# Expert-retrieval units of the tower kernel: dot products, scaling and summation rearranged across the Vector, Scalar and Tensor engines

A Trainium2 kernel in raw Bass, reviewed for correctness before it was run.

## The reference

~~~python
import numpy as np
import jax
import jax.numpy as jnp
def _softmax(x, axis=-1):
    return jax.nn.softmax(x, axis=axis)
def _gelu(x):
    return jax.nn.gelu(x, approximate=True)
def _silu(x):
    return jax.nn.silu(x)
def _sigmoid(x):
    return jax.nn.sigmoid(x)
def _layernorm(x, axis=-1, eps=1e-05):
    m = jnp.mean(x, axis=axis, keepdims=True)
    v = jnp.var(x, axis=axis, keepdims=True)
    return (x - m) / jnp.sqrt(v + eps)
def _scatter_add(tgt, idx, src, axis=0):
    return tgt.at[idx].add(src)
def _segment_sum(src, seg, n):
    return jax.ops.segment_sum(src, seg, n)
kernel_name = 'mk_audio_tower_d2_tok_audfeat512_r4_1dc763'
def setup_inputs(seed: int=0):
    np.random.seed(seed)
    _w = jnp.asarray
    def _rec_inputs():
        import jax
        import jax.numpy as jnp
        _rk = jax.random.key(seed)
        x = -0.0003702 + 0.999946 * jax.random.normal(jax.random.fold_in(_rk, 1), (64, 256, 64), jnp.float32)
        return x
    x = _rec_inputs()
    def _L0_tok_setup():
        import jax, jax.numpy as jnp
        import numpy as np
        CONTEXT_LEN = 3
        SUBSAMPLING = 3
        key = jax.random.key(seed)
        k1, k2, k3 = jax.random.split(key, 3)
        B, T, D = (32, 500, 64)
        OUT = 128
        x = jax.random.normal(k1, (B, T, D), dtype=jnp.float32)
        weight = jax.random.normal(k2, (OUT, D * CONTEXT_LEN), dtype=jnp.float32)
        weight = weight * (1.0 / np.sqrt(D * CONTEXT_LEN * OUT).astype(np.float32))
        bias = jax.random.normal(k3, (1, OUT), dtype=jnp.float32)
        return {'x': x, 'weight': weight, 'bias': bias}
    _L0_tok_all = _L0_tok_setup()
    _L0_tok_in = {k: v for k, v in _L0_tok_all.items() if k in ('weight', 'bias')}
    del _L0_tok_all
    def _L0_attn_setup():
        import jax, jax.numpy as jnp
        import numpy as np
        import math
        D_MODEL = 128
        key = jax.random.key(seed)
        k1, k2, k3 = jax.random.split(key, 3)
        X = jax.random.normal(k1, (4, 2048, D_MODEL), dtype=jnp.float32)
        s = 1.0 / math.sqrt(D_MODEL)
        W_v = jax.random.uniform(k2, (D_MODEL, D_MODEL), dtype=jnp.float32, minval=-s, maxval=s)
        W_theta = jax.random.uniform(k3, (D_MODEL, D_MODEL), dtype=jnp.float32, minval=-s, maxval=s)
        return {'X': X, 'W_v': W_v, 'W_theta': W_theta}
    _L0_attn_all = _L0_attn_setup()
    _L0_attn_in = {k: v for k, v in _L0_attn_all.items() if k in ('W_v', 'W_theta')}
    del _L0_attn_all
    def _L0_ffn_setup():
        import jax, jax.numpy as jnp
        import numpy as np
        import math
        D_MODEL = 128
        N_EXPERTS = 128
        TOP_K = 8
        N_HEADS = 8
        D_KEYS = 128
        HALF = D_KEYS // 2
        N_BATCH, T_SEQ = (2, 512)
        key = jax.random.key(seed)
        k1, k2, k3, k4, k5, k6 = jax.random.split(key, 6)
        queries = jax.random.normal(k1, (N_BATCH, T_SEQ, D_MODEL), dtype=jnp.float32)
        bound_q = 1.0 / math.sqrt(D_MODEL)
        Wq = jax.random.uniform(k2, (N_HEADS * D_KEYS, D_MODEL), minval=-bound_q, maxval=bound_q, dtype=jnp.float32)
        bq = jax.random.uniform(k3, (N_HEADS * D_KEYS,), minval=-bound_q, maxval=bound_q, dtype=jnp.float32)
        bound_k = 1.0 / math.sqrt(HALF)
        keys = jax.random.uniform(k4, (N_HEADS, 2, N_EXPERTS, HALF), minval=-bound_k, maxval=bound_k, dtype=jnp.float32)
        std = D_MODEL ** (-0.5)
        w_down_embed = std * jax.random.normal(k5, (N_EXPERTS * N_EXPERTS, D_MODEL), dtype=jnp.float32)
        w_up_embed = std * jax.random.normal(k6, (N_EXPERTS * N_EXPERTS, D_MODEL), dtype=jnp.float32)
        return {'queries': queries, 'Wq': Wq, 'bq': bq, 'keys': keys, 'w_down_embed': w_down_embed, 'w_up_embed': w_up_embed}
    _L0_ffn_all = _L0_ffn_setup()
    _L0_ffn_in = {k: v for k, v in _L0_ffn_all.items() if k in ('Wq', 'bq', 'keys', 'w_down_embed', 'w_up_embed')}
    del _L0_ffn_all
    def _L1_attn_setup():
        import jax, jax.numpy as jnp
        import numpy as np
        EPS = 0.001
        HEADS = 8
        DIM_HEAD = 64
        def _causal_linear_attn_bucket1(q, k, v):
            d = q.shape[-1]
            q = jax.nn.softmax(q, axis=-1) * d ** (-0.5)
            k = jnp.exp(k)
            k_cumsum = jnp.cumsum(k, axis=2)
            context = jnp.cumsum(k[..., :, None] * v[..., None, :], axis=2)
            D_inv = 1.0 / jnp.clip(jnp.einsum('bhnd,bhnd->bhn', k_cumsum, q), EPS, None)
            attn = jnp.einsum('bhnd,bhnde,bhn->bhne', q, context, D_inv)
            return attn
        key = jax.random.key(seed)
        ks = jax.random.split(key, 6)
        b, t, qd = (2, 512, 128)
        inner = HEADS * DIM_HEAD
        x = jax.random.normal(ks[0], (b, t, qd), dtype=jnp.float32)
        scale = 0.02
        Wq = scale * jax.random.normal(ks[1], (qd, inner), dtype=jnp.float32)
        Wk = scale * jax.random.normal(ks[2], (qd, inner), dtype=jnp.float32)
        Wv = scale * jax.random.normal(ks[3], (qd, inner), dtype=jnp.float32)
        Wo = scale * jax.random.normal(ks[4], (inner, qd), dtype=jnp.float32)
        bo = jnp.zeros((qd,), dtype=jnp.float32)
        return {'x': x, 'Wq': Wq, 'Wk': Wk, 'Wv': Wv, 'Wo': Wo, 'bo': bo}
    _L1_attn_all = _L1_attn_setup()
    _L1_attn_in = {k: v for k, v in _L1_attn_all.items() if k in ('Wq', 'Wk', 'Wv', 'Wo', 'bo')}
    del _L1_attn_all
    def _L1_ffn_setup():
        import jax, jax.numpy as jnp
        import numpy as np
        B, S, D = (32, 128, 128)
        E, H, O, K = (8, 512, 128, 2)
        key = jax.random.key(seed)
        ks = jax.random.split(key, 5)
        sc = lambda k, shape, scale: jax.random.normal(k, shape, jnp.float32) * scale
        return {'x': sc(ks[0], (B, S, D), 1.0), 'attn_w': sc(ks[1], (D, 1), 0.05), 'attn_b': jnp.zeros((1,), jnp.float32), 'gate_w': sc(ks[2], (D, E), 0.05), 'gate_b': jnp.zeros((E,), jnp.float32), 'w1': sc(ks[3], (E, D, H), 0.02), 'b1': jnp.zeros((E, H), jnp.float32), 'w2': sc(ks[4], (E, H, O), 0.02), 'b2': jnp.zeros((E, O), jnp.float32)}
    _L1_ffn_all = _L1_ffn_setup()
    _L1_ffn_in = {k: v for k, v in _L1_ffn_all.items() if k in ('attn_w', 'attn_b', 'gate_w', 'gate_b', 'w1', 'b1', 'w2', 'b2')}
    del _L1_ffn_all
    return {'x': x, 'L0_tok_weight': _L0_tok_in['weight'], 'L0_tok_bias': _L0_tok_in['bias'], 'L0_attn_W_v': _L0_attn_in['W_v'], 'L0_attn_W_theta': _L0_attn_in['W_theta'], 'L0_ffn_Wq': _L0_ffn_in['Wq'], 'L0_ffn_bq': _L0_ffn_in['bq'], 'L0_ffn_keys': _L0_ffn_in['keys'], 'L0_ffn_w_down_embed': _L0_ffn_in['w_down_embed'], 'L0_ffn_w_up_embed': _L0_ffn_in['w_up_embed'], 'L1_attn_Wq': _L1_attn_in['Wq'], 'L1_attn_Wk': _L1_attn_in['Wk'], 'L1_attn_Wv': _L1_attn_in['Wv'], 'L1_attn_Wo': _L1_attn_in['Wo'], 'L1_attn_bo': _L1_attn_in['bo'], 'L1_ffn_attn_w': _L1_ffn_in['attn_w'], 'L1_ffn_attn_b': _L1_ffn_in['attn_b'], 'L1_ffn_gate_w': _L1_ffn_in['gate_w'], 'L1_ffn_gate_b': _L1_ffn_in['gate_b'], 'L1_ffn_w1': _L1_ffn_in['w1'], 'L1_ffn_b1': _L1_ffn_in['b1'], 'L1_ffn_w2': _L1_ffn_in['w2'], 'L1_ffn_b2': _L1_ffn_in['b2']}
def reference(x, L0_tok_weight, L0_tok_bias, L0_attn_W_v, L0_attn_W_theta, L0_ffn_Wq, L0_ffn_bq, L0_ffn_keys, L0_ffn_w_down_embed, L0_ffn_w_up_embed, L1_attn_Wq, L1_attn_Wk, L1_attn_Wv, L1_attn_Wo, L1_attn_bo, L1_ffn_attn_w, L1_ffn_attn_b, L1_ffn_gate_w, L1_ffn_gate_b, L1_ffn_w1, L1_ffn_b1, L1_ffn_w2, L1_ffn_b2):
    import jax
    import jax.numpy as jnp
    def _L0_tok_ref(x, weight, bias):
        import jax, jax.numpy as jnp
        import numpy as np
        CONTEXT_LEN = 3
        SUBSAMPLING = 3
        B, T, D = x.shape
        l = CONTEXT_LEN
        N = T - l + 1
        spliced = jnp.concatenate([x[:, i:i + N, :] for i in range(l)], axis=-1)
        spliced = spliced[:, ::SUBSAMPLING, :]
        return jnp.einsum('bnk,ok->bno', spliced, weight) + bias[0]
    def _L0_attn_ref(X, W_v, W_theta):
        import jax, jax.numpy as jnp
        import numpy as np
        import math
        D_MODEL = 128
        n = X.shape[1]
        d = X.shape[2]
        XW_v = X @ W_v.T
        theta_X = X @ W_theta.T
        first_term = jnp.mean(XW_v, axis=1, keepdims=True)
        kv = jnp.einsum('bnd,bne->bde', theta_X, XW_v)
        second_term = X @ kv / (n * math.sqrt(d))
        return first_term + second_term
    def _L0_ffn_ref(queries, Wq, bq, keys, w_down_embed, w_up_embed):
        import jax, jax.numpy as jnp
        import numpy as np
        import math
        D_MODEL = 128
        N_EXPERTS = 128
        TOP_K = 8
        N_HEADS = 8
        D_KEYS = 128
        HALF = D_KEYS // 2
        N_BATCH, T_SEQ = (2, 512)
        N, T, D = queries.shape
        H, E, K = (N_HEADS, N_EXPERTS, TOP_K)
        q_tok = queries.reshape(-1, D)
        qh = q_tok @ Wq.T + bq
        qh = qh.reshape(-1, H, 2, HALF)
        sub_scores = jnp.einsum('nhcf,hcef->nhce', qh, keys)
        s, idx = jax.lax.top_k(sub_scores, K)
        all_scores = (s[:, :, 0, :, None] + s[:, :, 1, None, :]).reshape(-1, H, K * K)
        all_idx = (idx[:, :, 0, :, None] * E + idx[:, :, 1, None, :]).reshape(-1, H, K * K)
        best_s, best_pos = jax.lax.top_k(all_scores, K)
        indices = jnp.take_along_axis(all_idx, best_pos, axis=-1)
        w_down = w_down_embed[indices]
        w_up = w_up_embed[indices]
        x = jnp.einsum('nd,nhkd->nhk', q_tok, w_down)
        x = jax.nn.gelu(x)
        vals = x * jax.nn.softmax(best_s, axis=-1)
        out = jnp.einsum('nhk,nhkd->nd', vals, w_up)
        return out.reshape(N, T, D)
    def _L1_attn_ref(x, Wq, Wk, Wv, Wo, bo):
        import jax, jax.numpy as jnp
        import numpy as np
        EPS = 0.001
        HEADS = 8
        DIM_HEAD = 64
        def _causal_linear_attn_bucket1(q, k, v):
            d = q.shape[-1]
            q = jax.nn.softmax(q, axis=-1) * d ** (-0.5)
            k = jnp.exp(k)
            k_cumsum = jnp.cumsum(k, axis=2)
            context = jnp.cumsum(k[..., :, None] * v[..., None, :], axis=2)
            D_inv = 1.0 / jnp.clip(jnp.einsum('bhnd,bhnd->bhn', k_cumsum, q), EPS, None)
            attn = jnp.einsum('bhnd,bhnde,bhn->bhne', q, context, D_inv)
            return attn
        b, t, _ = x.shape
        q = x @ Wq
        k = x @ Wk
        v = x @ Wv
        split = lambda z: z.reshape(b, t, HEADS, DIM_HEAD).transpose(0, 2, 1, 3)
        q, k, v = (split(q), split(k), split(v))
        attn = _causal_linear_attn_bucket1(q, k, v)
        attn = attn.transpose(0, 2, 1, 3).reshape(b, t, HEADS * DIM_HEAD)
        return attn @ Wo + bo
    def _L1_ffn_ref(x, attn_w, attn_b, gate_w, gate_b, w1, b1, w2, b2):
        import jax, jax.numpy as jnp
        import numpy as np
        B, S, D = (32, 128, 128)
        E, H, O, K = (8, 512, 128, 2)
        scores = x @ attn_w + attn_b
        aw = jax.nn.softmax(scores, axis=1)
        pooled = jnp.sum(x * aw, axis=1)
        gates = jax.nn.softmax(pooled @ gate_w + gate_b, axis=-1)
        _, idx = jax.lax.top_k(gates, K)
        mask = jnp.sum(jax.nn.one_hot(idx, E, dtype=gates.dtype), axis=-2)
        g = gates * mask
        g = g / (jnp.sum(g, axis=-1, keepdims=True) + 1e-09)
        h = jax.nn.gelu(jnp.einsum('bsd,edh->ebsh', x, w1) + b1[:, None, None, :], approximate=False)
        eo = jax.nn.gelu(jnp.einsum('ebsh,eho->ebso', h, w2) + b2[:, None, None, :], approximate=False)
        return jnp.einsum('ebso,be->bso', eo, g)
    h = _L0_tok_ref(x, L0_tok_weight, L0_tok_bias)
    h = h + _L0_attn_ref(_layernorm(h, axis=-1), L0_attn_W_v, L0_attn_W_theta)
    h = h + _L0_ffn_ref(_layernorm(h, axis=-1), L0_ffn_Wq, L0_ffn_bq, L0_ffn_keys, L0_ffn_w_down_embed, L0_ffn_w_up_embed)
    h = h + _L1_attn_ref(_layernorm(h, axis=-1), L1_attn_Wq, L1_attn_Wk, L1_attn_Wv, L1_attn_Wo, L1_attn_bo)
    h = h + _L1_ffn_ref(_layernorm(h, axis=-1), L1_ffn_attn_w, L1_ffn_attn_b, L1_ffn_gate_w, L1_ffn_gate_b, L1_ffn_w1, L1_ffn_b1, L1_ffn_w2, L1_ffn_b2)
    return h
_drawn_inputs = setup_inputs
def setup_inputs(seed=0):
    import zlib
    import numpy as np
    out = dict(_drawn_inputs(seed))
    spreads = {'L1_attn_bo': (0.0, 0.1),
     'L1_ffn_gate_b': (0.0, 0.8),
     'L1_ffn_b1': (0.0, 0.8),
     'L1_ffn_b2': (0.0, 0.278)}
    factors = {'L0_ffn_bq': 3.468,
     'L1_attn_Wq': 8.0,
     'L1_attn_Wk': 8.0,
     'L1_ffn_attn_w': 8.0,
     'L1_ffn_gate_w': 3.295,
     'L1_ffn_w1': 3.634,
     'L1_ffn_w2': 3.327}
    for name, (base, spread) in spreads.items():
        noise = np.random.default_rng([zlib.crc32(name.encode()), seed]).standard_normal(out[name].shape)
        drawn = base * np.exp(spread * noise) if base else spread * noise
        out[name] = jnp.asarray(drawn.astype(out[name].dtype))
    for name, factor in factors.items():
        out[name] = (out[name] * factor).astype(out[name].dtype)
    return out
~~~

## The kernel before

This version passed the check below.

Parts that the change does not touch are left out, as marked.

~~~python
from contextlib import ExitStack
import concourse.bass as bass
from concourse import mybir
F32 = mybir.dt.float32
BF16 = mybir.dt.bfloat16
I32 = mybir.dt.int32
U32 = mybir.dt.uint32
ALU = mybir.AluOpType
ACT = mybir.ActivationFunctionType
AX = mybir.AxisListType
B, FRAMES, FEAT = 64, 256, 64
CTX = 3
N = 85
D = 128
KIN = CTX * FEAT // 2
HEADS, EXP, TOPK = 8, 128, 8
ROW = 2 * D
LH, LD = 8, 64
E, HID = 8, 512
HB = HID // D
LN_EPS = 1e-5
CLIP = 1e-3
DEN_EPS = 1e-9
NB = 3
GROUPS = B // NB
REST = B - GROUPS * NB
GT = NB * N
UNITS = 4
UR = HEADS * TOPK // UNITS
QSUM = 384
MAGIC = 0x5F3759DF
NEWTON = 3
EO = 4
USES = 3 * E
def tower(nc, xg, xl, tok_w, tok_b, wv_t, wth_t, pq_w, pq_b, pkeys, table, aq, ak, av, ao, abo,
          pool_w, pool_b, gate_w, gate_b, w1, b1, w2, b2, out, out_last):
    ctx = ExitStack()
    with ctx:
        def sb(name, shape, dt=F32):
            return ctx.enter_context(nc.sbuf_tensor(name, shape, dt))
        def bank(name):
            return ctx.enter_context(nc.psum_tensor(name, [128, 512], F32))
        def sem(name):
            return ctx.enter_context(nc.semaphore(name))
# ... lines 45 to 146 left out
        S = [bank("bank_s0"), bank("bank_s1")]
        U = bank("bank_u")
        Q = bank("bank_q")
        G = [bank("bank_l0"), bank("bank_l1")]
        X = [bank("bank_x0"), bank("bank_x1")]
# ... lines 152 to 177 left out
        t_dve = sem("t_dve")
        t_q = sem("t_q")
        t_qt_ps = sem("t_qt_ps")
        t_qt = sem("t_qt")
        t_qrep = sem("t_qrep")
        t_kept = sem("t_kept")
        t_sc_ps = sem("t_sc_ps")
        t_sc = sem("t_sc")
        t_idx = sem("t_idx")
        t_es = sem("t_es")
        t_ee = sem("t_ee")
        gathered = [sem(f"gathered{u}") for u in range(UNITS)]
        u_arg = sem("u_arg")
        u_th = sem("u_th")
        u_v = sem("u_v")
        u_up = sem("u_up")
        u_sum = sem("u_sum")
        t_red = sem("t_red")
        t_h2 = sem("t_h2")
        unpacked = sem("unpacked")
        l_dve = sem("l_dve")
        l_z2 = sem("l_z2")
        l_z2t_ps = sem("l_z2t_ps")
        l_z2t = sem("l_z2t")
        l_q_ps = sem("l_q_ps")
# ... lines 203 to 240 left out
        EARLY = 5 * 16
        LATE = 14 * 16
        NCONST = 11
# ... lines 244 to 251 left out
        def uses_between(lo, hi):
            return list(enumerate(uses))[place["hidden", lo, 0]:place["hidden", hi, 0] if hi < E else USES]
        def first(v):
            return isinstance(v, int) and v <= 0
        def batches(g):
# ... lines 257 to 259 left out
        class Chain:
# ... lines 261 to 268 left out
            def wait(self, back=0):
                self.eng.wait_ge(self.s, self.base + (self.n - back))
            def end(self):
                assert self.n == self.per, (self.s, self.n, self.per)
        def run_steps(eng, step):
# ... lines 274 to 283 left out
        def _(sp):
# ... lines 285 to 322 left out
            for dst, src in ((ring[:, 0, 0:4, :], pq_w), (ring[:, 0, 4:8, :], pkeys)):
                sp.dma_start(dst.rearrange("p a b -> p (a b)"), src).then_inc(loaded, 16)
            sp.dma_start(ring[:, 1, 0, 0:HEADS], pq_b).then_inc(loaded, 16)
            for dst, src in ((wv_s[:], wv_t), (wth_s[:], wth_t)):
                sp.dma_start(dst, src).then_inc(loaded, 16)
# ... lines 328 to 355 left out
        def _(pool):
            pool.memset(ident[:], 0.0).then_inc(pool_order, 1)
            pool.memset(ones[:], 1.0).then_inc(consts, 1)
            pool.memset(mean_col[:], 1.0 / N).then_inc(consts, 1)
# ... lines 360 to 378 left out
            pool.memset(halves[LD:D, 1:2], 1.0).then_inc(consts, 1)
            def gather(t, j, rows, first):
                pool.wait_ge(t_idx, t + 1)
                for u in range(UNITS):
                    if not first:
                        pool.wait_ge(u_sum, (t - 1) * UNITS + (u + 1))
                    pool.sem_inc(carried)
                    for k in range(UR):
# ... lines 387 to 395 left out
        def _(pe):
# ... lines 397 to 407 left out
            def a_gram_of(g, nb):
# ... lines 409 to 413 left out
                for b in range(nb):
                    ins = pe.transpose(S[1][:, b * N:b * N + N], z0[:, b, :], ident[0:N, 0:N])
                ins.then_inc(a_gram_ps, 1)
            def a_values(g, nb):
# ... lines 418 to 432 left out
                ins.then_inc(a_out_ps, 1)
            def t_turn(t, rows):
                pe.wait_ge(t_q, t + 1)
                pe.transpose(qtp[:, 0:rows], q_s[0:rows, :], ident[0:rows, 0:rows]).then_inc(t_qt_ps, 1)
            def t_scores(t, rows):
                pe.wait_ge(t_qt, t + 1)
                for c in range(4):
                    if c >= 2:
                        pe.wait_ge(t_sc, t * 4 + (c - 1))
                    cols = slice(c * 512, c * 512 + 512)
                    mm(S[c % 2][0:rows, :], qt_s[:, 0:rows], ck[:, cols], start=True, stop=False)
                    mm(S[c % 2][0:rows, :], ones3[:, 0:rows], cb3[:, cols], start=False, stop=True).then_inc(t_sc_ps, 1)
            def unit_sum(t, u, rows):
                pe.wait_ge(u_up, t * UNITS + (u + 1))
                if u == 0 and not first(t):
                    pe.wait_ge(t_red, t)
                for c in range(UR // 4):
                    ins = mm(U[0:rows, :], ident[0:rows, 0:rows], ring[0:rows, u, 4 * c:4 * c + 4, D:ROW],
                             start=(u == 0 and c == 0), stop=(u == UNITS - 1 and c == UR // 4 - 1))
                ins.then_inc(u_sum, 1)
            def l_turn(g, nb):
                pe.wait_ge(l_z2, g + 1)
                if not first(g):
                    pe.wait_ge(r_gb, g)
                for b in range(nb):
                    ins = pe.transpose(G[0][:, b * N:b * N + N], z2[:, b, :], ident[0:N, 0:N])
                ins.then_inc(l_z2t_ps, 1)
            def l_queries(g, nb, bs):
                for b in bs:
                    if b == 0:
                        pe.wait_ge(l_z2t, g + 1)
                    if b == 2:
                        pe.wait_ge(l_qs, batches(g) + 1)
                    if b < nb:
                        mm(G[(b + 1) % 2][0:N, :], z2t[:, b * N:b * N + N], aq_s[:], start=True, stop=True).then_inc(l_q_ps, 1)
            def l_keys(g, nb, half):
                n = nb * N
                if nb == NB or half == 1:
                    pe.wait_ge(l_qs, batches(g) + (2 + half if nb == NB else 1))
                for m in range(2):
                    w = ak_s[:, (2 * half + m) * D:(2 * half + m + 1) * D]
                    ins = mm(G[half][:, m * n:m * n + n], w, z2t[:, 0:n], start=True, stop=True)
                ins.then_inc(l_k_ps, 1)
            def l_values(g, nb):
                for b in range(nb):
                    if b < 2:
                        pe.wait_ge(l_k, g * 2 + (b + 1))
                    else:
                        pe.wait_ge(l_v, batches(g) + 1)
                    mm(G[b % 2][0:N, :], z2t[:, b * N:b * N + N], av_s[:], start=True, stop=True).then_inc(l_v_ps, 1)
            def l_queries_turn(g, nb):
                for b in range(nb):
                    if b == 0:
                        pe.wait_ge(l_v, batches(g) + 2) if nb == NB else pe.wait_ge(l_k, g * 2 + 2)
                    elif b == 1:
                        pe.wait_ge(l_v, batches(g) + 3)
# ... lines 489 to 524 left out
            def l_out(g, nb):
                for b in range(nb):
                    if b < 2:
                        pe.wait_ge(l_a, 2 * batches(g) + (2 * nb - 1 + (b if nb == NB else 1)))
                    else:
                        pe.wait_ge(l_at, batches(g) + 1)
# ... lines 531 to 534 left out
                for b in range(nb):
                    pe.wait_ge(l_at, batches(g) + (max(b, 1) + 1 if nb == NB else 1))
                    o = G[1][0:N, b * D:b * D + D]
                    for m in range(HB):
# ... lines 539 to 592 left out
            for c in range(4):
                pe.wait_ge(setup_ck, c + 1)
                for i in range(4):
                    half, h = c // 2, (c % 2) * 4 + i
                    r = slice(half * 64, half * 64 + 64)
                    ins = mm((G + X)[c][0:1, i * EXP:i * EXP + EXP], bq_r[r, h:h + 1], ky_r[r, h, :], start=True, stop=True)
                ins.then_inc(setup_ps, 1)
# ... lines 600 to 606 left out
            t_scores(0, N)
            pe.wait_ge(setup_dve, 4)
            def step(s, nxt, cur, att, moe):
                t0 = s * 2 - 1
                rows = 128 if cur == NB else N
                if moe:
                    spread_gates(s - 2, moe)
                if cur == NB:
                    t_turn(t0 + 1, 128)
                    t_scores(t0 + 1, 128)
                if moe:
                    experts(s - 2, moe, 1, 2)
                if cur == NB:
                    unit_sum(t0, 0, 128)
                if moe:
                    experts(s - 2, moe, 2, 3)
                if nxt:
                    a_tokens(s + 1, nxt)
                if moe:
                    experts(s - 2, moe, 3, 4)
                if cur == NB:
                    unit_sum(t0, 1, 128)
                if att:
                    if isinstance(s, int) and s == 1:
                        pe.wait_ge(late_loaded, LATE - 16)
                    l_turn(s - 1, att)
                    l_queries(s - 1, att, (0, 1))
                if moe:
                    experts(s - 2, moe, 4, 5)
                if att:
                    l_queries(s - 1, att, (2,))
                    l_keys(s - 1, att, 0)
                if nxt:
                    a_gram_of(s + 1, nxt)
                if cur == NB:
                    unit_sum(t0, 2, 128)
                if nxt:
                    a_values(s + 1, nxt)
                    a_kv_of(s + 1, nxt)
                    a_out(s + 1, nxt)
                if att:
                    l_keys(s - 1, att, 1)
                    l_values(s - 1, att)
                    l_queries_turn(s - 1, att)
                if att:
                    l_scores(s - 1, att, 0)
                if nxt:
                    t_turn(t0 + 2, 128)
                if att:
                    l_weighted(s - 1, 0)
                if nxt:
                    t_scores(t0 + 2, 128)
                if att == NB:
                    l_scores(s - 1, att, 1)
                if cur == NB:
                    unit_sum(t0, 3, 128)
                if att == NB:
                    l_weighted(s - 1, 1)
                    l_scores(s - 1, att, 2)
                if moe:
                    experts(s - 2, moe, 5, 6)
                if att == NB:
                    l_weighted(s - 1, 2)
                if cur:
                    unit_sum(t0 + 1, 0, rows)
                if moe:
                    experts(s - 2, moe, 6, 7)
                if att:
                    l_out(s - 1, att)
                if moe:
                    experts(s - 2, moe, 7, E)
                if cur:
                    unit_sum(t0 + 1, 1, rows)
                if att:
                    l_turn_out(s - 1, att)
                if cur:
                    unit_sum(t0 + 1, 2, rows)
                if att:
                    route(s - 1, att)
                    experts(s - 1, att, 0, 1)
                if cur:
                    unit_sum(t0 + 1, 3, rows)
            run_steps(pe, step)
        @block.scalar
        def _(act):
            def copy(o, i, scale=1.0):
                return act.activation(o, i, ACT.Copy, scale=scale)
            def a_rows(g, nb):
                act.wait_ge(a_tok, g + 1)
                copy(h0[:, 0:nb, :].rearrange("p b d -> p (b d)"), S[0][0:N, 0:nb * D]).then_inc(a_h0, 1)
            def a_gram_of(g, nb):
                act.wait_ge(a_gram_ps, g + 1)
                copy(gram[:, 0:nb, :].rearrange("p b d -> p (b d)"), S[0][:, 0:nb * D])
                copy(zmean[:, 0:nb], S[1][:, NB * N:NB * N + nb])
                copy(z0t[:, 0:nb, :].rearrange("p b n -> p (b n)"), S[1][:, 0:nb * N]).then_inc(a_gram, 1)
            def a_kv_of(g, nb):
# ... lines 703 to 706 left out
                copy(kv[:, 0:nb, :].rearrange("p b d -> p (b d)"), S[0][:, 0:nb * D],
                     scale=1.0 / (N * float(D) ** 0.5)).then_inc(a_kv, 1)
            def t_turn(t, j, rows):
                act.wait_ge(t_q, t + 1)
                act.wait_ge(t_qt_ps, t + 1)
                copy(qt_s[:, 0:rows], qtp[:, 0:rows]).then_inc(t_qt, 1)
                copy(qrep[0:rows, j, :], q_s[0:rows, :]).then_inc(t_qrep, 1)
            def t_keep(t, j, rows):
                if not isinstance(t, int) or t >= 2:
                    act.wait_ge(t_h2, t - 1)
                copy(hres[0:rows, j, :], h1p[0:rows, j, :]).then_inc(t_kept, 1)
            def t_scores(t, rows):
                if not first(t):
                    act.wait_ge(t_idx, t)
                for c in range(4):
                    act.wait_ge(t_sc_ps, t * 4 + (c + 1))
                    copy(sc[0:rows, 4 * c:4 * c + 4, :].rearrange("p a b -> p (a b)"), S[c % 2][0:rows, :]).then_inc(t_sc, 1)
            def t_soft(t, rows):
                act.wait_ge(t_es, t + 1)
                act.activation(es[0:rows, :, :], es[0:rows, :, :], ACT.Exp).then_inc(t_ee, 1)
            def unit_gelu(t, u, rows):
                act.wait_ge(u_arg, t * UNITS + (u + 1))
                act.activation(th[0:rows, :], xu[0:rows, :], ACT.Gelu_apprx_tanh).then_inc(u_th, 1)
            def unit_scale(t, u, rows):
                act.wait_ge(u_v, t * UNITS + (u + 1))
                for k in range(UR):
                    up = ring[0:rows, u, k, D:ROW]
                    ins = act.activation(up, up, ACT.Copy, scale=vu[0:rows, u, k:k + 1])
                ins.then_inc(u_up, 1)
            def l_turn(g, nb):
                n = nb * N
                act.wait_ge(l_z2t_ps, g + 1)
                copy(z2t[:, 0:n], G[0][:, 0:n]).then_inc(l_z2t, 1)
            def l_keys(g, nb, half):
                n = nb * N
                act.wait_ge(l_k_ps, g * 2 + (half + 1))
                act.activation(kt[:, 2 * half:2 * half + 2, 0:n],
                               G[half][:, 0:2 * n].rearrange("p (m n) -> p m n", m=2), ACT.Exp).then_inc(l_k, 1)
            def l_queries(g, nb):
                for b in range(nb):
                    act.wait_ge(l_qs, batches(g) + (b + 1))
# ... lines 748 to 762 left out
            def l_residual(g, nb):
                if not first(g):
                    act.wait_ge(m_acc, g * E - (E - 1))
                copy(h3t[:, 0:nb, :].rearrange("p b n -> p (b n)"), G[1][:, 0:nb * N]).then_inc(l_h3t, 1)
# ... lines 767 to 775 left out
            def experts(g, nb, lo, hi):
                n = nb * N
                for i, (what, e, half) in uses_between(lo, hi):
                    act.wait_ge(x_ps, g * USES + (i + 1))
                    if what == "hidden":
                        for m in range(2):
                            k = 2 * half + m
                            ins = act.activation(ht[:, e % 2, k, 0:n], X[i % 2][:, m * n:m * n + n], ACT.Gelu,
                                                 bias=b1_s[:, e, k:k + 1])
                    else:
                        if not (first(g) and e < EO):
                            act.wait_ge(m_acc, g * E + (e - EO + 1))
                        ins = act.activation(eo[:, e % EO, 0:nb, :].rearrange("p b n -> p (b n)"), X[i % 2][:, 0:n],
# ... lines 789 to 795 left out
            a_gram_of(0, REST)
            a_kv_of(0, REST)
            act.wait_ge(packed, 16)
            t_turn(0, 1, N)
            t_scores(0, N)
            t_keep(0, 1, N)
            t_soft(0, N)
            def step(s, nxt, cur, att, moe):
                t0 = s * 2 - 1
                rows = 128 if cur == NB else N
                if cur == NB:
                    unit_gelu(t0, 0, 128)
                    unit_scale(t0, 0, 128)
                if moe:
                    spread_gates(s - 2, moe)
                if cur == NB:
                    t_turn(t0 + 1, 1, 128)
                    t_scores(t0 + 1, 128)
                    t_keep(t0 + 1, 1, 128)
                if cur == NB:
                    unit_gelu(t0, 1, 128)
                if moe:
                    experts(s - 2, moe, 1, 3)
                if cur == NB:
                    unit_scale(t0, 1, 128)
                    t_soft(t0 + 1, 128)
                if nxt:
                    a_rows(s + 1, nxt)
                if cur == NB:
                    unit_gelu(t0, 2, 128)
                if moe:
                    experts(s - 2, moe, 3, 4)
                if cur == NB:
                    unit_scale(t0, 2, 128)
                if att:
                    l_turn(s - 1, att)
                if moe:
                    experts(s - 2, moe, 4, 5)
                if nxt:
                    a_gram_of(s + 1, nxt)
                if cur == NB:
                    unit_gelu(t0, 3, 128)
                if att:
                    l_keys(s - 1, att, 0)
                if nxt:
                    a_kv_of(s + 1, nxt)
                if att:
                    l_queries(s - 1, att)
                    l_keys(s - 1, att, 1)
                if cur:
                    unit_gelu(t0 + 1, 0, rows)
                if att:
                    l_values(s - 1, att)
                if cur == NB:
                    unit_scale(t0, 3, 128)
                if nxt:
                    t_turn(t0 + 2, 0, 128)
                    t_scores(t0 + 2, 128)
                if cur:
                    unit_gelu(t0 + 1, 1, rows)
                    unit_scale(t0 + 1, 0, rows)
                if moe:
                    experts(s - 2, moe, 5, 6)
                    experts(s - 2, moe, 6, 7)
                if att:
                    l_out(s - 1, att)
                if nxt:
                    t_keep(t0 + 2, 0, 128)
                if cur:
                    unit_scale(t0 + 1, 1, rows)
                if cur:
                    unit_gelu(t0 + 1, 2, rows)
                if moe:
                    experts(s - 2, moe, 7, E)
                if nxt:
                    t_soft(t0 + 2, 128)
                if cur:
                    unit_scale(t0 + 1, 2, rows)
                if att:
                    l_turn_out(s - 1, att)
                    l_residual(s - 1, att)
                if cur:
                    unit_gelu(t0 + 1, 3, rows)
                if att:
                    pool_soft(s - 1, att)
                if cur:
                    unit_scale(t0 + 1, 3, rows)
                if att:
                    gate_soft(s - 1, att)
                    experts(s - 1, att, 0, 1)
            run_steps(act, step)
        A_SHORT, L_SHORT = 14, 39
        A_STEPS, T_STEPS, L_STEPS, R_STEPS = 18, 76, 55, 13
        @block.vector
        def _(dve):
            tt, ts, stt = dve.tensor_tensor, dve.tensor_scalar, dve.scalar_tensor_tensor
            def rsqrt(sets):
                sets = [(ch, mv, w[:, 0, 0:nb], w[:, 1, 0:nb], w[:, 2, 0:nb], w[:, 3, 0:nb].bitcast(U32))
                        for ch, mv, w, nb in sets]
                for ch, mv, v, y, a, bits in sets:
                    ch.wait()
                    ch.did(ts(v, mv, LN_EPS, None, ALU.add))
                for ch, mv, v, y, a, bits in sets:
                    ch.wait()
                    ch.did(ts(bits, v.bitcast(U32), 1, None, ALU.logical_shift_right))
                for ch, mv, v, y, a, bits in sets:
                    ch.wait()
                    ch.did(ts(y.bitcast(I32), bits.bitcast(I32), -1.0, float(MAGIC), ALU.mult, ALU.add))
                for _ in range(NEWTON):
                    for ch, mv, v, y, a, bits in sets:
                        ch.wait()
                        ch.did(tt(a, y, y, ALU.mult))
                    for ch, mv, v, y, a, bits in sets:
                        ch.wait()
                        ch.did(stt(a, a, -0.5, v, ALU.mult, ALU.mult))
                    for ch, mv, v, y, a, bits in sets:
                        ch.wait()
                        ch.did(stt(y, a, 1.5, y, ALU.add, ALU.mult))
            def normalise(sets):
                for ch, src, dst, st, mv, w, nb, done in sets:
# ... lines 916 to 947 left out
            def l_rows(g, nb):
                dve.wait_ge(unpacked, moves(g) + (64 if nb == NB else 16))
                return Chain(dve, l_dve, g, L_STEPS, L_SHORT), h2, z2, st2, mv2, nw2, nb, l_z2
            def a_add(g, nb):
# ... lines 952 to 954 left out
                tt(h1[:, 0:nb, :].rearrange("p b d -> p (b d)"), S[1][0:N, 0:nb * D],
                   h0[:, 0:nb, :].rearrange("p b d -> p (b d)"), ALU.add).then_inc(a_h1, 1)
            def t_normalise(t, g, j, rows, nb=NB):
                r = slice(0, rows)
                ch = Chain(dve, t_dve, t, T_STEPS)
                dve.wait_ge(packed, moves(g) + (64 if nb == NB else 16))
                ch.did(dve.bn_stats(st1[r], h1p[r, j, :]))
                ch.wait()
# ... lines 963 to 966 left out
                if not first(t):
                    dve.wait_ge(t_qt_ps, t)
                    dve.wait_ge(t_qrep, t)
                ts(q_s[r], h1p[r, j, :], mv1[r, 0:1], nw1[r, 1, 0:1], ALU.subtract, ALU.mult).then_inc(t_q, 1)
                return ch
            def t_best(t, rows, ch, lo, hi):
# ... lines 973 to 988 left out
            def t_pairs(t, rows, ch):
# ... lines 990 to 1002 left out
                for h in range(HEADS):
                    ch.did(dve.max_index(pos[r, h, :], best[r, h, :], pair[r, h, :, :].rearrange("p a b -> p (a b)")))
                tt(es[r], best[r], best[r, :, 0:1].to_broadcast([rows, HEADS, TOPK]), ALU.subtract).then_inc(t_es, 1)
                return ch
            def t_decode(t, j, rows, ch):
# ... lines 1008 to 1014 left out
                for a in range(TOPK):
                    ch.did(stt(hit[r, :, :, a], ab[r].rearrange("p i (h k) -> p (i h) k", h=HEADS), float(a),
                               i8f[r, :, a].unsqueeze(2).to_broadcast([rows, 2 * HEADS, TOPK]), ALU.is_equal, ALU.mult))
                ch.wait()
                ch.did(dve.tensor_reduce(iab[r].rearrange("p i k -> p (i k)"), hits, AX.X, ALU.add))
                ch.wait()
                stt(idx[r, j, :], iab[r, 0, :], float(EXP), iab[r, 1, :], ALU.mult, ALU.add).then_inc(t_idx, 1)
            def t_share(t, j, rows, ch):
                r = slice(0, rows)
                dve.wait_ge(t_ee, t + 1)
                ch.did(dve.tensor_reduce(den[r, 0, :], es[r], AX.X, ALU.add))
                ch.wait()
                ch.did(dve.reciprocal(den[r, 1, :], den[r, 0, :]))
                ch.wait()
                ch.did(tt(smh[r, j, :].rearrange("p (h k) -> p h k", h=HEADS), es[r],
                          den[r, 1, :].unsqueeze(2).to_broadcast([rows, HEADS, TOPK]), ALU.mult))
                ch.wait()
                ch.end()
            def unit_dots(t, j, u, rows, latest=None):
                r = slice(0, rows)
                dve.wait_ge(gathered[u], t * (UR * 16) + UR * 16)
                if latest is not None:
                    dve.wait_ge(t_qrep, latest + 1)
                dve.sem_inc(carried)
                for k in range(UR):
                    w = ring[r, u, k, 0:D]
                    ins = dve.tensor_tensor_reduce(w, w, qrep[r, j, :], 1.0, 0.0, ALU.mult, ALU.add, xu[r, k:k + 1])
                ins.then_inc(u_arg, 1)
            def unit_share(t, j, u, rows):
                r = slice(0, rows)
                dve.wait_ge(u_th, t * UNITS + (u + 1))
                tt(vu[r, u, :], th[r], smh[r, j, u * UR:u * UR + UR], ALU.mult).then_inc(u_v, 1)
            def end_tile(t, g, j, rows):
                r = slice(0, rows)
                dve.wait_ge(u_sum, t * UNITS + UNITS)
                dve.tensor_reduce(usum[r], U[r].rearrange("p (k d) -> p d k", k=4), AX.X, ALU.add).then_inc(t_red, 1)
                if j == 1 and not first(g):
                    dve.wait_ge(unpacked, moves(g))
                if j == 0 and not first(g - 1):
                    dve.wait_ge(unpacked, moves(g - 1) + 32)
                dve.wait_ge(t_kept, t + 1)
                dve.wait_ge(t_red, t + 1)
                tt(h2p[r, j, :], usum[r], hres[r, j, :], ALU.add).then_inc(t_h2, 1)
            def l_queries(g, nb, ch, bs):
                for b in bs:
# ... lines 1060 to 1062 left out
                    q = G[(b + 1) % 2][0:N, :].rearrange("p (h d) -> p h d", h=LH)
                    ch.did(dve.tensor_reduce(mx[:, b, :], q, AX.X, ALU.max))
                    ch.wait()
                    tt(qe[:, b, :, :], q, mx[:, b, :].unsqueeze(2).to_broadcast([N, LH, LD]), ALU.subtract).then_inc(l_qs, 1)
            def l_bounds(g, nb, ch):
                dve.wait_ge(l_s_ps, 2 * batches(g) + 1)
                ch.did(ts(dn[:, 0:nb, 0, :], G[0][0:N, QSUM:QSUM + nb * LH].rearrange("p (b h) -> p b h", b=nb),
                          CLIP * float(LD) ** 0.5, None, ALU.mult))
            def l_mask(g, b):
                for odd in range(2):
                    dve.wait_ge(l_s_ps, 2 * batches(g) + (2 * b + 1 + odd))
                    tt(sm[:, odd, :, :], G[odd][0:N, 0:HB * N].rearrange("p (m n) -> p m n", m=HB),
                       causal[:].unsqueeze(1).to_broadcast([N, HB, N]), ALU.mult).then_inc(l_s, 1)
            def l_divide(g, b, ch):
                a = [G[odd][0:N, 0:HB * (LD + 1)].rearrange("p (m d) -> p m d", m=HB) for odd in range(2)]
# ... lines 1078 to 1086 left out
                for odd in range(2):
                    tt(at_s[:, b, :, :].rearrange("p (m o) d -> p o m d", o=2)[:, odd, :, :], a[odd][:, :, 0:LD],
                       heads(dn[:, b, 2, :], odd).unsqueeze(2).to_broadcast([N, HB, LD]), ALU.mult).then_inc(l_a, 1)
            def l_add(g, nb, ch):
                dve.wait_ge(l_o_ps, g + 1)
                tt(h3[:, 0:nb, :].rearrange("p b d -> p (b d)"), G[1][0:N, 0:nb * D],
                   h2[:, 0:nb, :].rearrange("p b d -> p (b d)"), ALU.add).then_inc(l_h3, 1)
                dve.wait_ge(l_h3, g + 1)
                normalise([(ch, h3, z3, st2, mv2, nw2, nb, l_z3)])
            def pool_scores(g, nb, ch):
# ... lines 1097 to 1101 left out
                ch.wait()
                tt(s, s, pmx[:, 0, 0:nb].unsqueeze(2).to_broadcast([1, nb, N]), ALU.subtract).then_inc(r_sub, 1)
            def pool_rows(g, nb, ch):
                s = pw[:, 0:nb, :]
# ... lines 1106 to 1109 left out
                ch.wait()
                tt(s, s, pmx[:, 1, 0:nb].unsqueeze(2).to_broadcast([1, nb, N]), ALU.mult).then_inc(r_aw, 1)
                dve.wait_ge(r_aw_ps, g + 1)
                ch.did(tt(pz[:, 0:nb, :], z3t[:, 0:nb, :], G[1][:, 0:nb * N].rearrange("p (b n) -> p b n", b=nb), ALU.mult))
                ch.wait()
                dve.tensor_reduce(pooled[:, 0:nb], pz[:, 0:nb, :], AX.X, ALU.add).then_inc(r_pool, 1)
                p = slice(0, nb)
                dve.wait_ge(r_gate_ps, g + 1)
# ... lines 1118 to 1182 left out
            dve.wait_ge(setup_dve, 5)
            tt(cbr, cb, cb3[0:1, :], ALU.subtract).then_inc(setup_dve, 1)
            a_add(0, REST)
            dve.wait_ge(setup_dve, 6)
            dve.tensor_copy(cbp[:, 0, :], cbr).then_inc(setup_dve, 1)
            dve.wait_ge(setup_dve, 7)
            tt(cb, cbr, cbp[:, 0, :], ALU.subtract).then_inc(setup_dve, 1)
            dve.wait_ge(setup_dve, 8)
            dve.tensor_copy(cbp[:, 1, :], cb).then_inc(setup_cb, 1)
            ch = t_normalise(0, 0, 1, N, REST)
            t_best(0, N, ch, 0, 4)
            t_pairs(0, N, ch)
            t_decode(0, 1, N, ch)
            t_share(0, 1, N, ch)
            def step(s, nxt, cur, att, moe):
                t0 = s * 2 - 1
                rows = 128 if cur == NB else N
                if cur == NB:
                    unit_dots(t0, 0, 0, 128)
                if moe:
                    gates(s - 2, moe)
                if cur == NB:
                    unit_share(t0, 0, 0, 128)
                if att:
                    end_tile(t0 - 1, s - 1, 1, 128 if att == NB else N)
                if cur == NB:
                    tc = t_normalise(t0 + 1, s, 1, 128)
                if cur == NB:
                    unit_dots(t0, 0, 1, 128, t0 + 1)
                    t_best(t0 + 1, 128, tc, 0, 2)
                    unit_share(t0, 0, 1, 128)
                if moe:
                    experts(s - 2, moe, 0, 2)
                if cur == NB:
                    t_best(t0 + 1, 128, tc, 2, 4)
                    t_pairs(t0 + 1, 128, tc)
                    t_decode(t0 + 1, 1, 128, tc)
                if cur == NB:
                    unit_dots(t0, 0, 2, 128)
                    t_share(t0 + 1, 1, 128, tc)
                    unit_share(t0, 0, 2, 128)
                if att and isinstance(s, int) and s == 1:
                    dve.wait_ge(late_loaded, LATE - 16)
                sets = ([l_rows(s - 1, att)] if att else []) + ([a_rows(s + 1, nxt)] if nxt else [])
                if sets:
                    normalise(sets)
# ... lines 1229 to 1233 left out
                if cur == NB:
                    unit_dots(t0, 0, 3, 128)
                if att:
                    l_queries(s - 1, att, lc, (2,))
                if cur == NB:
                    unit_share(t0, 0, 3, 128)
                if cur:
                    unit_dots(t0 + 1, 1, 0, rows)
                if nxt:
                    a_add(s + 1, nxt)
                if moe:
                    experts(s - 2, moe, 4, 5)
                if cur:
                    unit_share(t0 + 1, 1, 0, rows)
                if nxt:
                    tc = t_normalise(t0 + 2, s + 1, 0, 128, nxt)
                if att:
                    l_bounds(s - 1, att, lc)
                    l_mask(s - 1, 0)
                    l_divide(s - 1, 0, lc)
                if cur:
                    unit_dots(t0 + 1, 1, 1, rows, t0 + 2 if nxt else None)
                if att == NB:
                    l_mask(s - 1, 1)
                if nxt:
                    t_best(t0 + 2, 128, tc, 0, 2)
                if att == NB:
                    l_divide(s - 1, 1, lc)
                if cur:
                    unit_share(t0 + 1, 1, 1, rows)
                if cur == NB:
                    end_tile(t0, s, 0, 128)
                if att == NB:
                    l_mask(s - 1, 2)
                if nxt:
                    t_best(t0 + 2, 128, tc, 2, 4)
                if att == NB:
                    l_divide(s - 1, 2, lc)
                if nxt:
                    t_pairs(t0 + 2, 128, tc)
                    t_decode(t0 + 2, 0, 128, tc)
                if cur:
                    unit_dots(t0 + 1, 1, 2, rows)
                if moe:
# ... lines 1278 to 1295 left out
def kernel(**inputs):
# ... lines 1297 to 1331 left out
    for name, v in data.items():
        v = _np.ascontiguousarray(v)
        arrays[f"in_{name}_dram"] = v
        args.append(nc.dram_tensor(f"in_{name}_dram", v.shape, _mybir.dt.from_np(v.dtype), kind="ExternalInput").ap())
    outs = []
    for i, shape in enumerate([(GROUPS * D, GT), (D, REST * N)]):
        outs.append(nc.dram_tensor(f"out_{i}_dram", shape, F32, kind="ExternalOutput").ap())
# ... lines 1339 to 1344 left out
~~~

## The change

The change moves all per-unit work on the gathered expert rows, apart from the GELU, onto the Vector engine. Each unit's sixteen fused multiply-reduce instructions become two broadcast multiplies and two reductions. The sixteen scaled copies on the Scalar engine and the identity matmuls into `U` become one broadcast multiply and one reduction, with each unit writing its own 128-column quarter of `U`. `end_tile` moves ahead of the next tile's first `unit_share`, so the quarters are read before they are overwritten.

~~~diff
--- before.py
+++ after.py
@@ -186,8 +186,9 @@
         t_idx = sem("t_idx")
         t_es = sem("t_es")
         t_ee = sem("t_ee")
         gathered = [sem(f"gathered{u}") for u in range(UNITS)]
+        u_dve = sem("u_dve")
         u_arg = sem("u_arg")
         u_th = sem("u_th")
         u_v = sem("u_v")
         u_up = sem("u_up")
@@ -441,16 +442,8 @@
                         pe.wait_ge(t_sc, t * 4 + (c - 1))
                     cols = slice(c * 512, c * 512 + 512)
                     mm(S[c % 2][0:rows, :], qt_s[:, 0:rows], ck[:, cols], start=True, stop=False)
                     mm(S[c % 2][0:rows, :], ones3[:, 0:rows], cb3[:, cols], start=False, stop=True).then_inc(t_sc_ps, 1)
-            def unit_sum(t, u, rows):
-                pe.wait_ge(u_up, t * UNITS + (u + 1))
-                if u == 0 and not first(t):
-                    pe.wait_ge(t_red, t)
-                for c in range(UR // 4):
-                    ins = mm(U[0:rows, :], ident[0:rows, 0:rows], ring[0:rows, u, 4 * c:4 * c + 4, D:ROW],
-                             start=(u == 0 and c == 0), stop=(u == UNITS - 1 and c == UR // 4 - 1))
-                ins.then_inc(u_sum, 1)
             def l_turn(g, nb):
                 pe.wait_ge(l_z2, g + 1)
                 if not first(g):
                     pe.wait_ge(r_gb, g)
@@ -615,18 +608,14 @@
                     t_turn(t0 + 1, 128)
                     t_scores(t0 + 1, 128)
                 if moe:
                     experts(s - 2, moe, 1, 2)
-                if cur == NB:
-                    unit_sum(t0, 0, 128)
                 if moe:
                     experts(s - 2, moe, 2, 3)
                 if nxt:
                     a_tokens(s + 1, nxt)
                 if moe:
                     experts(s - 2, moe, 3, 4)
-                if cur == NB:
-                    unit_sum(t0, 1, 128)
                 if att:
                     if isinstance(s, int) and s == 1:
                         pe.wait_ge(late_loaded, LATE - 16)
                     l_turn(s - 1, att)
@@ -637,10 +626,8 @@
                     l_queries(s - 1, att, (2,))
                     l_keys(s - 1, att, 0)
                 if nxt:
                     a_gram_of(s + 1, nxt)
-                if cur == NB:
-                    unit_sum(t0, 2, 128)
                 if nxt:
                     a_values(s + 1, nxt)
                     a_kv_of(s + 1, nxt)
                     a_out(s + 1, nxt)
@@ -657,36 +644,26 @@
                 if nxt:
                     t_scores(t0 + 2, 128)
                 if att == NB:
                     l_scores(s - 1, att, 1)
-                if cur == NB:
-                    unit_sum(t0, 3, 128)
                 if att == NB:
                     l_weighted(s - 1, 1)
                     l_scores(s - 1, att, 2)
                 if moe:
                     experts(s - 2, moe, 5, 6)
                 if att == NB:
                     l_weighted(s - 1, 2)
-                if cur:
-                    unit_sum(t0 + 1, 0, rows)
                 if moe:
                     experts(s - 2, moe, 6, 7)
                 if att:
                     l_out(s - 1, att)
                 if moe:
                     experts(s - 2, moe, 7, E)
-                if cur:
-                    unit_sum(t0 + 1, 1, rows)
                 if att:
                     l_turn_out(s - 1, att)
-                if cur:
-                    unit_sum(t0 + 1, 2, rows)
                 if att:
                     route(s - 1, att)
                     experts(s - 1, att, 0, 1)
-                if cur:
-                    unit_sum(t0 + 1, 3, rows)
             run_steps(pe, step)
         @block.scalar
         def _(act):
             def copy(o, i, scale=1.0):
@@ -726,14 +703,8 @@
                 act.activation(es[0:rows, :, :], es[0:rows, :, :], ACT.Exp).then_inc(t_ee, 1)
             def unit_gelu(t, u, rows):
                 act.wait_ge(u_arg, t * UNITS + (u + 1))
                 act.activation(th[0:rows, :], xu[0:rows, :], ACT.Gelu_apprx_tanh).then_inc(u_th, 1)
-            def unit_scale(t, u, rows):
-                act.wait_ge(u_v, t * UNITS + (u + 1))
-                for k in range(UR):
-                    up = ring[0:rows, u, k, D:ROW]
-                    ins = act.activation(up, up, ACT.Copy, scale=vu[0:rows, u, k:k + 1])
-                ins.then_inc(u_up, 1)
             def l_turn(g, nb):
                 n = nb * N
                 act.wait_ge(l_z2t_ps, g + 1)
                 copy(z2t[:, 0:n], G[0][:, 0:n]).then_inc(l_z2t, 1)
@@ -804,9 +775,8 @@
                 t0 = s * 2 - 1
                 rows = 128 if cur == NB else N
                 if cur == NB:
                     unit_gelu(t0, 0, 128)
-                    unit_scale(t0, 0, 128)
                 if moe:
                     spread_gates(s - 2, moe)
                 if cur == NB:
                     t_turn(t0 + 1, 1, 128)
@@ -816,18 +786,15 @@
                     unit_gelu(t0, 1, 128)
                 if moe:
                     experts(s - 2, moe, 1, 3)
                 if cur == NB:
-                    unit_scale(t0, 1, 128)
                     t_soft(t0 + 1, 128)
                 if nxt:
                     a_rows(s + 1, nxt)
                 if cur == NB:
                     unit_gelu(t0, 2, 128)
                 if moe:
                     experts(s - 2, moe, 3, 4)
-                if cur == NB:
-                    unit_scale(t0, 2, 128)
                 if att:
                     l_turn(s - 1, att)
                 if moe:
                     experts(s - 2, moe, 4, 5)
@@ -845,48 +812,39 @@
                 if cur:
                     unit_gelu(t0 + 1, 0, rows)
                 if att:
                     l_values(s - 1, att)
-                if cur == NB:
-                    unit_scale(t0, 3, 128)
                 if nxt:
                     t_turn(t0 + 2, 0, 128)
                     t_scores(t0 + 2, 128)
                 if cur:
                     unit_gelu(t0 + 1, 1, rows)
-                    unit_scale(t0 + 1, 0, rows)
                 if moe:
                     experts(s - 2, moe, 5, 6)
                     experts(s - 2, moe, 6, 7)
                 if att:
                     l_out(s - 1, att)
                 if nxt:
                     t_keep(t0 + 2, 0, 128)
                 if cur:
-                    unit_scale(t0 + 1, 1, rows)
-                if cur:
                     unit_gelu(t0 + 1, 2, rows)
                 if moe:
                     experts(s - 2, moe, 7, E)
                 if nxt:
                     t_soft(t0 + 2, 128)
-                if cur:
-                    unit_scale(t0 + 1, 2, rows)
                 if att:
                     l_turn_out(s - 1, att)
                     l_residual(s - 1, att)
                 if cur:
                     unit_gelu(t0 + 1, 3, rows)
                 if att:
                     pool_soft(s - 1, att)
-                if cur:
-                    unit_scale(t0 + 1, 3, rows)
                 if att:
                     gate_soft(s - 1, att)
                     experts(s - 1, att, 0, 1)
             run_steps(act, step)
         A_SHORT, L_SHORT = 14, 39
-        A_STEPS, T_STEPS, L_STEPS, R_STEPS = 18, 76, 55, 13
+        A_STEPS, T_STEPS, U_STEPS, L_STEPS, R_STEPS = 18, 76, 3, 55, 13
         @block.vector
         def _(dve):
             tt, ts, stt = dve.tensor_tensor, dve.tensor_scalar, dve.scalar_tensor_tensor
             def rsqrt(sets):
@@ -1031,20 +989,34 @@
                 ch.wait()
                 ch.end()
             def unit_dots(t, j, u, rows, latest=None):
                 r = slice(0, rows)
+                ch = Chain(dve, u_dve, t * UNITS + u, U_STEPS)
                 dve.wait_ge(gathered[u], t * (UR * 16) + UR * 16)
                 if latest is not None:
                     dve.wait_ge(t_qrep, latest + 1)
-                dve.sem_inc(carried)
-                for k in range(UR):
-                    w = ring[r, u, k, 0:D]
-                    ins = dve.tensor_tensor_reduce(w, w, qrep[r, j, :], 1.0, 0.0, ALU.mult, ALU.add, xu[r, k:k + 1])
-                ins.then_inc(u_arg, 1)
+                half = UR // 2
+                for i in range(2):
+                    w = ring[r, u, i * half:i * half + half, 0:D]
+                    ch.did(tt(w, w, qrep[r, j, :].unsqueeze(1).to_broadcast([rows, half, D]), ALU.mult))
+                for i in range(2):
+                    ch.wait(1)
+                    sums = dve.tensor_reduce(xu[r, i * half:i * half + half], ring[r, u, i * half:i * half + half, 0:D],
+                                             AX.X, ALU.add)
+                    if i == 0:
+                        ch.did(sums)
+                    else:
+                        sums.then_inc(u_arg, 1)
+                ch.end()
             def unit_share(t, j, u, rows):
                 r = slice(0, rows)
                 dve.wait_ge(u_th, t * UNITS + (u + 1))
                 tt(vu[r, u, :], th[r], smh[r, j, u * UR:u * UR + UR], ALU.mult).then_inc(u_v, 1)
+                dve.wait_ge(u_v, t * UNITS + (u + 1))
+                up = ring[r, u, :, D:ROW]
+                tt(up, up, vu[r, u, :].unsqueeze(2).to_broadcast([rows, UR, D]), ALU.mult).then_inc(u_up, 1)
+                dve.wait_ge(u_up, t * UNITS + (u + 1))
+                dve.tensor_reduce(U[r, u * D:u * D + D], up.rearrange("p k d -> p d k"), AX.X, ALU.add).then_inc(u_sum, 1)
             def end_tile(t, g, j, rows):
                 r = slice(0, rows)
                 dve.wait_ge(u_sum, t * UNITS + UNITS)
                 dve.tensor_reduce(usum[r], U[r].rearrange("p (k d) -> p d k", k=4), AX.X, ALU.add).then_inc(t_red, 1)
@@ -1200,12 +1172,12 @@
                 if cur == NB:
                     unit_dots(t0, 0, 0, 128)
                 if moe:
                     gates(s - 2, moe)
+                if att:
+                    end_tile(t0 - 1, s - 1, 1, 128 if att == NB else N)
                 if cur == NB:
                     unit_share(t0, 0, 0, 128)
-                if att:
-                    end_tile(t0 - 1, s - 1, 1, 128 if att == NB else N)
                 if cur == NB:
                     tc = t_normalise(t0 + 1, s, 1, 128)
                 if cur == NB:
                     unit_dots(t0, 0, 1, 128, t0 + 1)
@@ -1242,8 +1214,10 @@
                 if nxt:
                     a_add(s + 1, nxt)
                 if moe:
                     experts(s - 2, moe, 4, 5)
+                if cur == NB:
+                    end_tile(t0, s, 0, 128)
                 if cur:
                     unit_share(t0 + 1, 1, 0, rows)
                 if nxt:
                     tc = t_normalise(t0 + 2, s + 1, 0, 128, nxt)
@@ -1260,10 +1234,8 @@
                 if att == NB:
                     l_divide(s - 1, 1, lc)
                 if cur:
                     unit_share(t0 + 1, 1, 1, rows)
-                if cur == NB:
-                    end_tile(t0, s, 0, 128)
                 if att == NB:
                     l_mask(s - 1, 2)
                 if nxt:
                     t_best(t0 + 2, 128, tc, 2, 4)
~~~

## The check

The check is the build for the chip, then a run in the instruction-level simulator with its race detector on. The run must end, and the outputs must be finite and agree with the reference within bounds. The ways it can end:

A. it passes
B. a data race: two accesses to the same memory (SBUF, PSUM or DRAM) that nothing orders, a PSUM bank conflict among them
C. a semaphore race: a wait that different increments can meet, or an increment or clear that is not ordered with a wait and can change what the wait sees
D. deadlock or hang: instructions wait on each other for ever, whether the build finds the cycle, the simulator stops, or the run times out
E. NaN or inf turns up in an output or on the way
F. wrong values: finite, but they differ from the reference by more than the check allows
G. a read of memory that was never written or still holds another tile's data, or an access out of bounds
H. the build refuses the kernel: no space, an operand or instruction that the hardware rules do not allow, or a check of the builder such as low-precision accumulation
I. the chip stops the program with an error

## The review, before the run

**Riskiest: reuse of `U` between tiles.** The matmuls used to guard it with `pe.wait_ge(t_red, t)`, which is gone. Now `unit_share(t, j, 0)` overwrites `U[r, 0:D]`, so `end_tile(t-1)` must come earlier on the Vector engine.
- `end_tile(t0 - 1, ...)` now precedes `unit_share(t0, 0, 0, 128)`.
- `end_tile(t0, s, 0, 128)` now precedes `unit_share(t0 + 1, 1, 0, rows)` and follows `unit_share(t0, 0, 3, 128)`.
- `end_tile` itself waits on `t_red`, so its read of `U` has finished before the next write.

Only the Vector engine touches `U` in the steps, so no bank conflict remains there. The four quarters cover all 512 columns on `rows` partitions, and `end_tile` reads exactly those. For tile 0 both sides use 85 rows. The output is fp32, which the PSUM page of the Trainium skill allows the Vector engine to write.

**Same-engine read after write.** The Trainium skill's VectorE page says such a read needs a semaphore.
- In `unit_dots`, two multiplies make n=2, and `ch.wait(1)` waits for base+1, the first product. The first reduction makes n=3, and the next `ch.wait(1)` waits for base+2, the second product.
- `ch.end()` sees 3 = `U_STEPS`. The chain index `t * UNITS + u` rises by one per unit in program order, so the bases are contiguous.
- In `unit_share`, `vu` is guarded by `u_v`, `up` by `u_up`, and `U` by `u_sum` in `end_tile`. Each gets one increment per unit from one in-order engine.

**`xu` and `th`.** `u_arg` sits only on the second reduction, while the GELU reads both halves. The old code likewise put it on the last of sixteen instructions. Each `unit_share(u)` waits on `u_th` before the next `unit_dots` rewrites `xu`. The next GELU waits on a `u_arg` issued after `th` was read.

**`ring` slots.** The gather refills slot u after `u_sum >= (t-1)*UNITS+(u+1)`. That increment now comes from the reduction reading `up`. The dot instructions are earlier on the same engine and also finish through `u_arg` and `u_th`. Scalar and Tensor no longer touch the slots in the steps.

**Waits lost on Tensor and Scalar.** This area deserves the least trust, because a removed wait may have ordered something else transitively.
- `S`: `t_scores` for the next tile is ordered by `t_qt`, behind the older copies on the Scalar engine. `a_tokens` could not have leaned on `unit_sum(t0, 0)`: at s=1 that waited on a scale issued before the score copies. Its own wait is in lines not shown.
- `G` and `X`: step 22 has `att == NB` and no current tile, so it ran these sequences without any unit wait in the version that passed.
- `qrep`: `t_turn(t0+2)` waits on `t_q`, issued after every `unit_dots(t0, ...)`.
- `hres` keeps its `t_h2` wait. `h0` reuse stays ordered by the GELU's `u_arg` wait.

**Dropped `carried` increment.** No shown code waits on it, and ordinary `tensor_tensor` calls elsewhere follow waits directly. A hidden consumer is the residual doubt.

**Deadlock.** The new waits in `unit_share` are on the Vector engine's own earlier instructions. The moved `end_tile(t0)` waits on `t_kept`, set by the Scalar engine in step s-1. It also waits on `unpacked >= moves(s-1)+32`, already implied by the `moves(s-1)+64` wait in `l_rows` when s >= 2; at s=1 that branch is skipped. The earlier `end_tile(t0-1)` passes only one `unit_share`. Overwriting `h2` early is no new exposure, since `end_tile(t0)` already preceded `l_add`.

**Shapes and values.** `w` is [rows, 8, 128] against a broadcast `qrep`. `up` is [rows, 16, 128] against a broadcast `vu`, then reduced as "p d k" to 128 columns. Quarters by unit sum to the same total as before. `ring` goes through fp32 identity matmuls in the old code, and `U` is an fp32 bank, so no low-precision accumulation appears in `U`. All eight calls each of `unit_sum` and `unit_scale` are removed.

Chances: A 86%, B 4%, C 2%, D 2%, E 1%, F 2%, G 1%, H 2%, I 0%.

Forecast: A

## The result

The version passed the check. It also gave the right result on a Trainium2 chip.

## Which parts matter

Each of these was run through the same check:

- the change without its part at lines 1038 to 1265 (from `dve.sem_inc(carried)`) of the kernel before: deadlocked ("DeadlockException: Deadlock detected! / simulate(): machine quiescent with 32 timeline(s) still parked — deadlock: /   core 0 I-16389: parked on SemWait { wait: SyncWait { sync_type: semaphore, id: 140, ant_name: Some("u_arg"), wait_mode: sem_ge_imm, wait_value: Some(5), wait_reg: None }, receive_overhead_ns: 8 }")

## Why

**Reuse of `U` is the riskiest place.** The old guard, `pe.wait_ge(t_red, t)` before the first matmul of a tile, is gone. In its place is program order on the Vector engine.
- `end_tile(t0 - 1, ...)` now comes before `unit_share(t0, 0, 0, 128)`.
- `end_tile(t0, s, 0, 128)` now comes after `unit_share(t0, 0, 3, 128)` and before `unit_share(t0 + 1, 1, 0, rows)`.

Inside `end_tile`, `dve.wait_ge(u_sum, t * UNITS + UNITS)` waits for all four quarters. `dve.wait_ge(t_red, t + 1)` then waits until the read of `U` has completed.

Had the first call stayed in its old place, unit 0 of the next tile would have overwritten `U[r, 0:D]` first. The sum would then mix one quarter of the new tile with three of the old. Had the second stayed, two quarters would have been overwritten. By the counts, no wait would hang, since `u_sum` would already be high enough. Neither slip was run.

**Product, then reduction, in `unit_dots`.** Two multiplies bring the chain's count to 2, so the first `ch.wait(1)` waits for base+1, the first product. The first reduction brings it to 3, so the second `ch.wait(1)` waits for base+2, the second product. `ch.end()` needs 3, which is `U_STEPS`. A `back` one larger would let each reduction start without waiting for its product (not run).

**Scale, then sum, in `unit_share`.** `vu` is waited for through `u_v`, the scaled rows through `u_up`, and the quarter of `U` through `u_sum`. Each gets one increment per unit, so `t * UNITS + (u + 1)` is met exactly.

**Ring slots.** The gather waits `u_sum >= (t - 1) * UNITS + (u + 1)`. That increment used to sit on the last of the four matmuls that read the slot and now sits on the reduction that reads it. The count is unchanged, four per tile.

**The run with a part left out.** It kept the removals on the Tensor and Scalar engines but not the Vector part from `dve.sem_inc(carried)` on. No instruction was then left to increment `u_sum`.

The tool names one parked wait: `u_arg`, value 5. In `unit_gelu`, `t * UNITS + (u + 1)` is 5 for t=1, u=0. On the Scalar engine that is the opening call of `step` at s=1, where `t0` is 1. Its holder is `unit_dots(1, 0, 0, 128)`, the opening call of `step` on the Vector engine, which waits `gathered[0] >= 512` before it can increment `u_arg`. Those rows come from the Pool gather of tile 1, which waits `u_sum >= 1`.

So Scalar waits for Vector, Vector for Pool, and Pool for an increment that no code issues. This is a missing producer, not a circle of waits. The chain beyond the printed `u_arg` line is derived from the code.

**What stays open.** The left-out part is large, so its run shows only that the removed producers need their replacements. It does not separately test the two `end_tile` moves, the chain waits or the dropped `carried` increment; only the passing check and the chip run cover them. The bodies of `Chain` and `run_steps` are partly left out above.

## On a chip

This version also gave the right result on a Trainium2 chip, though one right run does not show every timing. The Trainium skill's VectorE page reports stale same-engine reads on the chip where no semaphore separates writer and reader. By the code, each new read after write here has a wait (`ch.wait(1)`, `u_v`, `u_up`, `u_sum`).

## The review in hindsight

The forecast was right. The deciding step was to start from the guard that vanished, `pe.wait_ge(t_red, t)`, and to find what replaces it. The review placed both `end_tile` calls against the first overwriting `unit_share` and noted that `end_tile` completes its read through `t_red`. The count of `ch.wait(1)` against the three chain steps and the `u_sum` count at the gather closed the next two risks. The run with the Vector part left out agrees that the removed Tensor and Scalar work needs its replacement there.

One step is weaker than it reads. The review closes low-precision accumulation with "`ring` goes through fp32 identity matmuls in the old code" and the fp32 bank `U`, but the declarations of `ring`, of `ident` and of `xu`, which takes the other sums, are not among the lines printed. Only the fp32 banks and the fp32 default of `sb` are. The passing build settles the point, not that sentence. The `carried` increment was fairly left as a residual doubt, and the pass answers it for this kernel.

## What to carry to other kernels

When work moves between engines, list every semaphore that the removed instructions incremented and find the new instruction that supplies the same count per trip. With the replacement left out here, the run deadlocked, and the printed wait, on `u_arg`, was on a different semaphore from `u_sum`, which had lost its producer and still had waiters. When a cross-engine guard on a buffer disappears because its reader and writer now share one engine, check that the last reader now precedes the first overwrite in program order and waits for its own completion. On the Vector engine, put a wait between a write and a read of the same bytes.
